# A change to a kernel

A Trainium2 kernel in raw Bass. Each change is traced through the code before it is run; then its result is given, and at the end why.

## The inputs

From the reference program:

~~~python
kernel_name = 'mk_xattn_ffn_d2_seqx_r4_28ab5e'
~~~

The reference program's inputs, by name, type and shape:

~~~text
x: float32 [4, 512, 256]
ctx_1024: float32 [4, 512, 256]
L0_xattn_Wq: float32 [256, 256]
L0_xattn_bq: float32 [256]
L0_xattn_Wk: float32 [256, 256]
L0_xattn_bk: float32 [256]
L0_xattn_Wv: float32 [256, 256]
L0_xattn_bv: float32 [256]
L0_xattn_Er: float32 [512, 16]
L0_ffn_ln1_w: float32 [256]
L0_ffn_ln1_b: float32 [256]
L0_ffn_ln2_w: float32 [256]
L0_ffn_ln2_b: float32 [256]
L0_ffn_Wqkv: float32 [256, 768]
L0_ffn_bqkv: float32 [768]
L0_ffn_Wo: float32 [256, 256]
L0_ffn_bo: float32 [256]
L0_ffn_gate_W: float32 [256, 8]
L0_ffn_fc1_w: float32 [8, 1024, 256]
L0_ffn_fc1_b: float32 [8, 1024]
L0_ffn_fc2_w: float32 [8, 256, 1024]
L0_ffn_fc2_b: float32 [8, 256]
L1_xattn_Wq: float32 [256, 16, 64]
L1_xattn_bq: float32 [16, 64]
L1_xattn_Wk: float32 [256, 16, 64]
L1_xattn_bk: float32 [16, 64]
L1_xattn_Wv: float32 [256, 16, 64]
L1_xattn_bv: float32 [16, 64]
L1_xattn_Wo: float32 [16, 64, 256]
L1_xattn_bo: float32 [256]
L1_ffn_router_w: float32 [16, 256]
L1_ffn_router_b: float32 [16]
L1_ffn_expert_w: float32 [16, 256, 256]
~~~

## The kernel

This version passes the check below. Parts that the changes do not touch are left out, as marked.

~~~python
from contextlib import ExitStack
import concourse.bass as bass
from concourse import mybir
ALU = mybir.AluOpType
ACT = mybir.ActivationFunctionType
AX = mybir.AxisListType
F32 = mybir.dt.float32
F32R = mybir.dt.float32r
BF16 = mybir.dt.bfloat16
I32 = mybir.dt.int32
P = 128
D = 256
DK = D // P
B, S = 4, 512
T = B * S
TB = T // P
RT = S // P
H0, DH0 = 16, 16
HG = P // DH0
IT = P // HG
VW0 = DH0 + 1
# ... lines 22 to 31 left out
LOW = -3e38
NT0 = TOP0 * T // P + E0 - 1
NTAB = TB + E0 * E0 + NT0 + E0
HQ = 4
# ... lines 36 to 55 stand in the diff
for _n in range(B + 3):
    T_USES += [("t", _n, _k) for _k in range(DK) if _n < B]
    T_USES += [("w", 2 * (_n - 1) + _i) for _i in range(2) if 0 <= _n - 1 < B]
    T_USES += [("i",)] * (_n == 1)
    T_USES += [("n", _n - 2, _k) for _k in range(DK) if 0 <= _n - 2 < B]
    T_USES += [("g", _n - 3)] * (_n >= 3)
T_USES += [("g", B - 1)] * (("g", B - 1) not in T_USES)
T_AT = {use: i for i, use in enumerate(T_USES)}
# ... lines 64 to 67 left out
    for before, tb in zip(order, order[1:]):
# ... lines 69 to 71 left out
def head_of(g, j):
    return g // 2 * 2 * HQ + 2 * j + g % 2
def columns_of(g):
    return slice(g // 2 * P, g // 2 * P + P), slice(DH0 * (g % 2), DH0 * (g % 2) + DH0)
NUA = RT * HQ // 2
A_USES = [("l", 0), ("l", 1), ("q", 0), ("k", 0), ("q", 1)] + [("v", _t) for _t in range(RT)] + [("l", 2), ("l", 3)]
for _n in range(NJ + 1):
    A_USES += [("k", (_n + 1) // 2)] * (_n % 2 == 1 and _n + 1 < NJ)
    A_USES += [("h", _n // 2 - 3)] * (_n in (8, 12, 16))
    A_USES += [("q", (_n + 4) // 2)] * (_n % 2 == 0 and _n + 4 < NJ)
    A_USES += [("h", (_n - 7) // 2)] * (_n in (7, 11, 15))
    A_USES += [("v", _n + RT)] * (_n < TB - RT)
    A_USES += [("l", _i) for _i in range(4, TB // 2)] * (_n == 0)
    A_USES += [("p", _n - 1), ("o", _n - 1)] * (_n >= 1)
A_AT = {use: i for i, use in enumerate(A_USES)}
A_W = {use: i for i, use in enumerate([_u for _u in A_USES if _u[0] != "p"])}
A_GROUPS, A_UPTO, A_BY = [], [], {"act": 0, "dve": 0}
for _t in range(NJ * NUA):
    _r, _pr = divmod(_t % NUA, 2)
    for _js in ([(0, 1)] if _r < 2 else [(0,), (1,)]):
        _who = "act" if (_r, _pr) == (3, 0) else "dve"
        A_BY[_who] += 1
        A_GROUPS.append((_t, _js, _who, A_BY[_who]))
    A_UPTO.append(len(A_GROUPS))
# ... lines 96 to 134 left out
LOW_AT = {_use: _i for _i, _use in enumerate(LOWS)}
WH_AT = {_use: _i for _i, _use in enumerate([_use for _use in LOWS if _use[0] not in "kq"])}
RH_AT = {_use: _i for _i, _use in enumerate([_use for _use in LOWS if _use[0] in "kq"])}
# ... lines 138 to 143 left out
for _name, _n in [("bq0", 2), ("bk0", 2), ("ln1w", 2), ("ln1b", 2), ("ln2w", 2), ("ln2b", 2), ("bqkv", 6),
                  ("bq1", HP), ("bk1", HP)]:
    COLS[_name] = _at
    _at += _n
NCOLS = _at
def build(nc, A, out):
    with ExitStack() as ctx:
        sem = lambda name: ctx.enter_context(nc.semaphore(name))
        base = nc.sbuf_base + 31 & ~31
        at = [base]
        def region(nbytes):
            o = at[0]
            at[0] += nbytes + 31 & ~31
            assert at[0] <= nc.sbuf_usable_end, at[0]
            return o
        def place(name, shape, dt, o=None):
            n = 1
            for s in shape[1:]:
                n *= s
            nbytes = n * (2 if dt == BF16 else 4)
            return nc.alloc_sbuf_tensor_at(name, shape, dt, offset=region(nbytes) if o is None else o)
        KB = 1024
# ... lines 166 to 168 left out
        rR1 = region(32 * KB)
        NT = place("NT", [P, DK, T], F32)
        rVE = region(TB * H0 * VW0 * 4)
        rPT = region(28 * KB)
        rPb = region(8 * KB)
        rW0 = region(6 * KB)
        rWF = region(8 * KB)
        rQS = region(8 * KB)
# ... lines 177 to 180 left out
        ON = place("ON", [P, TB, D], F32, rR1 + 16 * KB)
        EN = [place(f"EN{r}", [P, HQ, P * r + P], F32, rQB + KB * r * (r + 1)) for r in range(RT)]
# ... lines 183 to 185 left out
        SR = [place(f"SR{r}", [P, HQ, P * r + P], F32, rR1 + KB * r * (r + 1)) for r in range(RT)]
        SN = [place(f"SN{i}", [P, S], F32, rR1 + 20 * KB + 2 * KB * i) for i in range(6)]
        PTa = [[place(f"PTa{i}_{r}", [P, HQ, P * r + P], F32, rPT + 20 * KB * i + KB * r * (r + 1)) for r in range(RT)]
               for i in range(2)]
        WAq = place("WAq", [P, DK, D], F32, rWF)
        WAk = place("WAk", [P, DK, D], F32, rWF + 2 * KB)
        WAv = place("WAv", [P, DK, D], F32, rQS)
        Ka = [place(f"Ka{i}", [P, S], F32, o) for i, o in enumerate((rQS + 2 * KB, rQS + 4 * KB, rWF + 6 * KB))]
        ErP = [place("ErP0", [P, S], F32, rQS + 6 * KB), place("ErP1", [P, S], F32, rWF + 4 * KB)]
        tmpA = [place(f"tmpA{i}", [P, RT, HQ * DH0], F32, rnrm + KB * i) for i in range(2)]
        bpad = place("bpad", [P, 2, 16], F32)
        hmask = place("hmask", [P, 2], F32)
        bq0s = place("bq0s", [P, 2], F32)
        WFs = place("WFs", [P, DK, 2 * D], F32, rWF)
# ... lines 200 to 211 stand in the diff
                enumerate((rQB + 30 * KB, rQB + 31 * KB, rW0 + 4 * KB, rW0 + 5 * KB))]
        sdh = place("sdh", [P, 2, TB], F32)
        rsh = place("rsh", [P, 2, TB], F32)
        eps2_c = place("eps2_c", [P, 1], F32)
        EW = place("EW", [P, E0, (DK * F0 + FK * D)], F32, rQB)
        assert rPT + 16 * KB >= rQB + E0 * 16 * KB
        NM = place("NM", [P, TB, D], F32, rPT + 16 * KB)
        xin = [place(f"xin{i}", [P, D], F32, rW0 + KB * i) for i in range(2)]
        ysb = [place(f"ysb{i}", [P, D], F32, rW0 + 2 * KB + KB * i) for i in range(2)]
        xT = place("xT", [P, DK, P], F32, rW0 + 4 * KB)
        W1c = [place(f"W1c{i}", [P, DK * F0], F32, rPT + 16 * KB + 8 * KB * i) for i in range(2)]
        hT = [place(f"hT{i}", [P, FK, P], F32, rWF + 4 * KB * i) for i in range(2)]
        B1 = place("B1", [P, FK, E0], F32)
        b1c = [place(f"b1c{i}", [P, FK], F32) for i in range(2)]
        rconst = place("rconst", [P, 2 * P], F32, rWF)
        rtab = place("rtab", [P, NTAB], F32, rWF + KB)
        pick = place("pick", [P, NT0, E0], F32, rWF + 2 * KB)
        iota = place("iota", [P, P], F32, rWF + 6 * KB)
        none = place("none", [P, E0], F32, rWF + 7 * KB + 256)
        thr = place("thr", [P, NT0], F32, rWF + 6 * KB + 512)
        above = place("above", [P, TOP0, TB, NT0], BF16, rWF + KB * 7 // 2)
        high = place("high", [P, TB], F32, rWF + 7 * KB)
        low = [place(f"low{i}", [P, TB], F32, rWF + 7 * KB + 64 + 64 * i) for i in range(TOP0)]
        idcol = place("idcol", [P, 1], F32, rWF + 7 * KB + 192)
        picks = place("picks", [P, 8, P], BF16, rnrm)
        marks = place("marks", [P, TOP0, TB, 2, NT0], BF16, rW0)
# ... lines 238 to 240 left out
        msk = place("msk", [P, TB, E0], F32, rPT + 34 * KB)
        rk = place("rk", [P, TB + 1, E0], F32, rPT + 35 * KB)
# ... lines 243 to 249 left out
        YP0 = [place(f"YP0_{b}", [P, RT, D], F32, o) for b, o in
               enumerate((rQB + 16 * KB, rPT + 16 * KB, rR1 + 24 * KB, rR1 + 28 * KB))]
        halves = lambda name, shape, o, size: (place(name + "h", shape, F32R, o), place(name + "l", shape, F32R, o + size),
                                               place(name, shape, F32, o + size))
        WK = [halves(f"WK{i}", [P, DK, P], rR1 + 2 * KB * i, KB) for i in range(2)]
        WQ = [halves(f"WQ{i}", [P, DK, P], rR1 + 4 * KB + 2 * KB * i, KB) for i in range(2)]
        WV = halves("WV", [P, DK, VG * P], rR1 + 8 * KB, 4 * KB)
        WKX = place("WKX", [P, DK, (NK0 - 1) * P], F32, rR1 + 8 * KB)
        KX = [place(f"KX{i}", [P, S], F32, rR1 + 16 * KB + 2 * KB * i) for i in range(NK0 - 1)]
        NTH = [place("NTH0", [P, S], F32R, rmask), place("NTH1", [P, S], F32R, rdump)]
        NTL = place("NTL", [P, DK, T], F32R, rR1 + 32 * KB)
        WO1 = place("WO1", [P, 8, D], F32, rR1 + 24 * KB)
        CT = [halves(f"CT{i}", [P, DK, S], rKT + 8 * KB * i, 4 * KB) for i in range(2)]
        KH = [place(f"KH{i}", [P, S], F32R, rR1 + 16 * KB + 2 * KB * i) for i in range(2)]
        QH = [place(f"QH{i}", [P, S], F32R, rR1 + 20 * KB + 2 * KB * i) for i in range(2)]
        KL = [place(f"KL{i}", [P, S], F32R, rPT + 24 * KB + 2 * KB * i) for i in range(2)]
        QL = [place(f"QL{i}", [P, S], F32R, rPT + 20 * KB + 2 * KB * i) for i in range(2)]
        PT1 = [place(f"PTb{i}", [P, 2, RT, S], F32, rQB + 16 * KB * i) for i in range(2)]
        O1T = [place("O1T0", [P, HP, S], F32, rPT), place("O1T1", [P, HP, S], F32, rVE)]
        K1 = [place(f"K1_{i}", [P, S], F32, rPT + 24 * KB + 2 * KB * i) for i in range(2)]
        Q1 = [place(f"Q1_{i}", [P, S], F32, rPT + 20 * KB + 2 * KB * i) for i in range(2)]
        V1 = [place(f"V1_{i}", [P, VG, P], F32, rQS + 2 * KB * i if i < 4 else rPT + 16 * KB + 2 * KB * (i - 4))
              for i in range(NV1)]
        P1 = [place(f"P1_{i}", [P, 2, S], F32, (rPb if i < 2 else rWF) + 4 * KB * (i % 2)) for i in range(4)]
# ... lines 274 to 276 left out
        rows1 = place("rows1", [P, H1 * DH1 + D], F32, rW0)
        WE = place("WE", [P, E1, DK, D], F32, rQB)
        WE0 = place("WE0", [P, 2, DK, D], F32, rW0)
# ... lines 280 to 304 left out
        PD = [ctx.enter_context(nc.psum_tensor(f"PS{i}", [P, 2, 512], F32)) for i in range(4)]
        PS = [PD[i // 2][:, i % 2, :] for i in range(8)]
        SB, TRA = PS[2:5], PS[5:7]
        TR1, OUT1, GB = PS[4:6], PS[6], PS[7]
        STB, MB = PS[4:7], PS[7]
        HQ8 = P // HQ
# ... lines 311 to 339 left out
        ln_sem = {t: {k: sem(f"ln{t}_{k}") for k in ("var", "sd", "nrm")} for t in range(5)}
# ... lines 341 to 344 left out
        a_w = [[sem(f"a_rel_written{i}_{r}") for r in range(RT)] for i in range(2)]
# ... lines 346 to 370 left out
        f_max = sem("f_max")
        f_st = sem("f_scores_transposed")
        f_ex = sem("f_exp")
        f_ca = sem("f_causal")
# ... lines 375 to 377 left out
        f_mr = sem("f_bank_read")
# ... lines 379 to 415 left out
        s_ws = sem("moe1_weights_split")
        SUMS = sums_order(list(range(TB)))
        def keys_of(m):
            return KX[m - 2] if 2 <= m <= NK0 else K1[m % 2]
# ... lines 420 to 425 stand in the diff
            sp.dma_start(X[:, 0:RT], tokens[:, 0:RT]).then_inc(ld["x0"], 16)
            sp.dma_start(idf[:], A["ident"]).then_inc(ld["const"], 16)
            sp.dma_start(cols[:], A["cols"]).then_inc(ld["const"], 16)
            sp.dma_start(WAq[:], A["wq0T"].rearrange("(k p) n -> p k n", p=P)).then_inc(ld["w0"], 16)
            sp.wait_ge(s_erz, 2)
            for j in range(HQ):
                for e in range(2):
                    o = HQ8 * j + DH0 * e
                    sp.dma_start(ErP[e][o:o + DH0, :], A["ErT"]).then_inc(ld["er"], 16)
# ... lines 435 to 438 left out
            for i, r in enumerate(("bv0", "bvf", "bof")):
# ... lines 440 to 450 left out
            def rel_read(n, r):
                w = HQ * (P * r + P)
                if n:
                    sp.wait_ge(a_tt, (n - 1) * NSU + HQ * r + HQ)
# ... lines 455 to 483 left out
            sp.wait_ge(f_st, NJ * NUF)
# ... lines 485 to 491 left out
            sp.wait_ge(f_mr, M_AT["ot", NJ - 1] + 1)
# ... lines 493 to 566 left out
        def _(pool):
# ... lines 568 to 571 left out
            nc.gpsimd.memset(maskw[:], 0.0).then_inc(s_causal, 1)
            pool.wait_ge(s_causal, 1)
            nc.gpsimd.affine_select(maskw[:, S - P:], maskw[:, S - P:], [[-1, P]], ALU.is_ge, -1e30, base=0,
                                    channel_multiplier=1).then_inc(s_causal, 1)
            def rel_mask(n, r):
                pool.wait_ge(a_r[r], 16 * (n + 1))
                diag = SR[r][:, :, r * P:r * P + P]
                nc.gpsimd.affine_select(diag, diag, [[0, HQ], [-1, P]], ALU.is_ge, -1e30, base=0, channel_multiplier=1)\
                    .then_inc(a_pl, 1)
            def add_to_x(n):
                b, g = divmod(n, HGS)
                pool.wait_ge(a_mr, A_AT["o", n] + 1)
                half, d = columns_of(g)
                x = X[:, b * RT:b * RT + RT, half].rearrange("p r (j w) -> p r j w", j=HQ)[:, :, :, d]
                nc.gpsimd.tensor_tensor(x, x, tmpA[n % 2][:].rearrange("p r (j d) -> p r j d", d=DH0), ALU.add)\
# ... lines 587 to 594 left out
            def residual_h(tb):
                pool.wait_ge(ln_sem["h"]["nrm"], RT * (tb // RT) + RT)
                nc.gpsimd.tensor_scalar(Hs[:, tb], X[:, tb], mv[:, tb, 0:1], rsh[:, 0, tb:tb + 1], ALU.subtract, ALU.mult)\
                    .then_inc(s_hs, 1)
                pool.wait_ge(s_hs, tb + 1)
                nc.gpsimd.tensor_tensor(Hs[:, tb], Hs[:, tb], rows0[:, 2], ALU.add).then_inc(s_hb, 1)
# ... lines 601 to 613 stand in the diff
            pool.wait_ge(s_nm, 16 * B)
            pool.wait_ge(s_inv, 3)
            for j in range(NT0):
                if j >= 2:
# ... lines 618 to 639 left out
            def add_bias(tb):
                pool.wait_ge(ln_sem[3]["nrm"], tb + 1)
                nc.gpsimd.tensor_tensor(X[:, tb], X[:, tb], rows1[:, H1 * DH1:], ALU.add).then_inc(s_xb, 1)
# ... lines 643 to 678 left out
        def _(pe):
            mm = nc.tensor.matmul
# ... lines 681 to 723 left out
            def scores_a(n, u):
                r, pr = divmod(u, 2)
# ... lines 726 to 750 left out
            def transposes_a(t):
# ... lines 752 to 754 left out
                for i in range(A_UPTO[t - 1] if t else 0, A_UPTO[t]):
                    if i >= 2:
                        _, _, who, k = A_GROUPS[i - 2]
# ... lines 758 to 794 left out
            def keep_warm(count):
                for _ in range(count):
                    mm(PD[2][:, 0, 0:P], idf[:], idf[:], start=True, stop=True)
# ... lines 798 to 804 left out
            pe.wait_ge(ld["er"], 32 * HQ)
# ... lines 806 to 848 left out
                        out_to_tokens_a(n - 1)
            def bank_f(use):
                if M_AT[use]:
                    pe.wait_ge(f_mr, M_AT[use])
# ... lines 853 to 885 stand in the diff
                    rows_mm.then_inc(f_nat, 1)
            def values_f(n):
                bank_f(("p", n))
# ... lines 889 to 899 stand in the diff
            def other_f(use):
                bank = bank_f(use)
                if use[0] == "hk":
                    _, b, half = use
                    last = keys_h(bank, b, half)
                elif use[0] == "h":
                    last = tokens_h(use[1])
                else:
                    _, b, x = use
                    for i in range(2):
                        tb = b * RT + 2 * x + i
                        last = project(bank[:, i * D:i * D + D], lambda k: NT[:, k, tb * P:tb * P + P], lambda k: WFv[:, k, :], D)
                last.then_inc(f_mw, 1)
            def max_to_rows(n):
                bank_f(("mx", n))
                pe.wait_ge(f_max, n * NSU + NSU)
                for r in range(RT):
                    last = nc.tensor.transpose(MB[:, r * P:r * P + P], MX[n % 2][:, r, :], idf[:])
                last.then_inc(f_mw, 1)
            def out_to_tokens(n):
                bank_f(("ot", n))
                for r in range(RT):
                    last = nc.tensor.transpose(MB[:, r * P:r * P + P], OS[n % 2][:, r * P:r * P + P], idf[:])
                last.then_inc(f_mw, 1)
            pe.wait_ge(f_mz, 1)
            pe.wait_ge(f_hr, 2)
            pe.wait_ge(a_tt, NJ * NSU)
            pe.wait_ge(a_mr, len(A_USES))
            pe.wait_ge(ld["wvo"], 32)
            for g in range(AHEAD):
# ... lines 930 to 955 stand in the diff
                bank = t_free(pe, ("t", b, k))
                for q in range(RT):
                    last = nc.tensor.transpose(bank[:, q * P:q * P + P], ON[:, b * RT + q, k * P:k * P + P], idf[:])
                last.then_inc(t_write(("t", b, k)), 1)
# ... lines 960 to 967 left out
            def counts_t():
                bank = t_free(pe, ("i",))
                pe.wait_ge(ld["route"], 32)
                mm(bank[:, 0:P], rconst[:, P:], rconst[:, 0:P], start=True, stop=True, skip_group_check=True)
                mm(bank[:, P:P + 1], rconst[:, 0:P], rconst[:, P:P + 1], start=True, stop=True, skip_group_check=True)\
                    .then_inc(t_write(("i",)), 1)
                pe.wait_ge(s_none, 1)
                mm(PS[4][:, 0:(TB + 1) * E0].rearrange("p (t e) -> p t e", e=E0), rconst[:, P:],
                   none[:].unsqueeze(1).to_broadcast([P, TB + 1, E0]), start=True, stop=False, skip_group_check=True)
# ... lines 977 to 982 left out
            def gate_t(b):
# ... lines 984 to 986 left out
                for q in range(RT):
                    t = slice((b * RT + q) * P, (b * RT + q + 1) * P)
                    for k in range(DK):
                        last = mm(bank[:, q * E0:q * E0 + E0], NT[:, k, t], GW[:, k, :], start=(k == 0), stop=(k == DK - 1),
                                  skip_group_check=True)
                last.then_inc(t_write(("g", b)), 1)
            def ranks_t(b):
                pe.wait_ge(s_rt["mask"], b + 1)
                of = lambda t0, t1: PS[4][:, t0 * E0:t1 * E0]
                mm(of(RT * b, RT * b + RT), rconst[:, 0:P], msk[:, RT * b:RT * b + RT, :].rearrange("p t e -> p (t e)"),
                   start=False, stop=False, skip_group_check=True)
                for tb in range(RT * b, RT * b + RT):
                    last = mm(of(tb + 1, TB + 1).rearrange("p (t e) -> p t e", e=E0), rconst[:, P:],
                              msk[:, tb:tb + 1, :].to_broadcast([P, TB - tb, E0]), start=False, stop=(tb == TB - 1),
# ... lines 1001 to 1007 stand in the diff
                for k in range(DK):
                    if n < B:
                        attended_t(n, k)
# ... lines 1011 to 1023 left out
            def keep_busy(count):
                for _ in range(count):
                    mm(PS[6], idf[:], idf[:].unsqueeze(1).to_broadcast([P, RT, P]), start=True, stop=True)
            keep_busy(3)
            for g in range(TOP0 * TB):
# ... lines 1029 to 1032 left out
                mm(PS[5][:, 0:2 * NT0], picks[:, g % 8, :], marks[:, i, tb].rearrange("p c j -> p (c j)"), start=(g == 0),
# ... lines 1034 to 1041 left out
            def down(j, s, e):
                pe.wait_ge(s_e["hT"], j + 1)
                for f in range(FK):
                    o = DK * F0 + f * D
                    last = mm(PS[5][:, 0:D], hT[s][:, f, :], EW[:, bass.ds(e, 1), o:o + D].rearrange("p e d -> p (e d)"),
                              start=(f == 0), stop=(f == FK - 1))
                last.then_inc(s_e["yp"], 1)
            def moe0_tile(j, s, xin_count, first=False, last=False):
# ... lines 1050 to 1055 left out
                for f in range(FK):
                    for k in range(DK):
                        o = k * F0 + f * P
                        ins = mm(PS[1 + 2 * s + f // 4][:, f % 4 * P:f % 4 * P + P], W1c[s][:, o:o + P], xT[:, k, :],
                                 start=(k == 0), stop=(k == DK - 1), skip_group_check=True)
# ... lines 1061 to 1322 left out
        def _(act):
# ... lines 1324 to 1328 left out
            def tokens_a(i):
                act.wait_ge(a_mw, A_W["l", i] + 1)
                af(NT[:, :, 2 * i * P:2 * (i + 1) * P], MB[:].rearrange("p (k t) -> p k t", k=DK), ACT.Copy).then_inc(a_mr, 1)
            def rel_copy_first(n, r):
                q, w = n * RT + r, P * r + P
                act.wait_ge(a_e, q + 1)
                to = PTa[1][r] if n else EN[r]
                af(to[:, 0:2, :], PD[2 * q % 3][:, :, 0:w], ACT.Copy).then_inc(a_en, 1)
            def queries_a(m):
                act.wait_ge(a_mw, A_W["q", m] + 1)
                af(QPa[m % 3][:], MB[:], ACT.Identity, scale=DH0 ** -0.5, bias=bq0s[:, m % 2:m % 2 + 1])\
                    .then_inc(a_mr, 1)
            def keys_a(m):
                act.wait_ge(a_mw, A_W["k", m] + 1)
                for e in range(2):
                    last = af(Ka[(2 * m + e) % 3][:], MB[:], ACT.Identity, scale=hmask[:, e:e + 1],
                              bias=bpad[:, e, 2 + m % 2:3 + m % 2])
                last.then_inc(a_mr, 1)
            def rel_copy(n, u):
                r, pr = divmod(u, 2)
                act.wait_ge(a_e, 2 * RT + (n - 2) * NUA + u + 1)
                if pr == 0:
                    held = 0 if n == 2 else n - 1
                    act.wait_ge(a_w[held % 2][r], 16 * (held // 2 + 1))
                h = 2 * (1 - pr)
                af(EN[r][:, h:h + 2, :], PD[0][:, :, 0:P * r + P], ACT.Copy).then_inc(a_en, 1)
            def exp_a(n, u):
                w, ku = P * (u // 2) + P, n * NSU + 2 * u
                for i in range(2):
                    act.wait_ge(a_tt, ku + i + 1)
                    sn = SN[(ku + i) % 6][:, 0:w]
                    af(sn, sn, ACT.Exp, bias=nm[:, (ku + i) % 16:(ku + i) % 16 + 1], scale=-1.0).then_inc(a_ex, 1)
            def weights_a(t):
                n, u = divmod(t, NUA)
                r, pr = divmod(u, 2)
                for i in range(A_UPTO[t - 1] if t else 0, A_UPTO[t]):
                    _, js, who, _ = A_GROUPS[i]
                    if who == "act":
# ... lines 1367 to 1371 left out
                        j = 2 * pr + js[0]
                        af(PTa[n % 2][r][:, j:j + len(js), :], TRA[i % 2][:, 0:len(js) * (r + 1) * P], ACT.Copy)\
                            .then_inc(a_pt[who], 1)
            def copy_out_a(n):
# ... lines 1376 to 1378 left out
                af(OSa[n % 2][:], MB[:], ACT.Copy).then_inc(a_mr, 1)
            def sqrt_h(b):
# ... lines 1381 to 1383 left out
                af(sdh[:, 1, t], mv[:, t, 1], ACT.Sqrt, scale=1.0 + LN_EPS, bias=eps2_c[:, 0:1])\
                    .then_inc(ln_sem["h"]["sd"], 1)
            def tokens_h(i):
                for k in range(DK):
                    w, bcol = COLS["ln1w"] + k, COLS["ln1b"] + k
                    last = af(NT[:, k, 2 * i * P:2 * (i + 1) * P], MB[:, 2 * k * P:2 * (k + 1) * P], ACT.Identity,
                              scale=cols[:, w:w + 1], bias=cols[:, bcol:bcol + 1])
# ... lines 1391 to 1394 left out
            def keys_h(bank, b, half):
                for e in range(2):
                    last = af(KP[:, 2 * half + e, b * S:b * S + S], bank[:], ACT.Identity, scale=hmask[:, e:e + 1],
                              bias=bpad[:, e, 14 + half:15 + half])
                return last
# ... lines 1400 to 1406 stand in the diff
            tokens_a(0)
            tokens_a(1)
            act.wait_ge(s_bp, 3)
            queries_a(0)
# ... lines 1411 to 1420 left out
            for n in range(NJ + 1):
                for u in range(NUA):
# ... lines 1423 to 1446 left out
                    if n == NJ and u == 3:
                        act.wait_ge(a_tt, (NJ - 1) * NSU + 2 * HQ)
                        act.wait_ge(f_hw, 2)
                        queries_h(PS[1], 0).then_inc(f_hr, 1)
                    if n < NJ:
# ... lines 1452 to 1459 stand in the diff
                    return
                act.wait_ge(f_mw, M_W[use] + 1)
                last = tokens_h(use[1]) if use[0] == "h" else keys_h(MB, use[1], use[2])
# ... lines 1463 to 1474 stand in the diff
                if n >= 2:
                    act.wait_ge(f_mw, M_W["ot", n - 2] + 1)
# ... lines 1477 to 1496 stand in the diff
            def sqrt_t(b):
                act.wait_ge(ln_sem[2]["var"], b + 1)
                t = slice(RT * b, RT * b + RT)
                af(sd[:, t], mv[:, t, 1], ACT.Sqrt, bias=eps_c[:, 0:1]).then_inc(ln_sem[2]["sd"], 1)
            def normalised_t(b):
                bank = t_written(act, ("n", b, 0))
                w, bcol = COLS["ln2w"], COLS["ln2b"]
                af(NT[:, 0, b * S:b * S + S], bank[:], ACT.Identity, scale=cols[:, w:w + 1], bias=cols[:, bcol:bcol + 1])\
# ... lines 1505 to 1513 left out
            def tokens(j):
                act.wait_ge(s_e["xt"], j + 1)
                for k in range(DK):
                    w, bcol = COLS["ln2w"] + k, COLS["ln2b"] + k
                    last = af(xT[:, k, :], PS[0][:, k * P:k * P + P], ACT.Identity, scale=cols[:, w:w + 1],
# ... lines 1519 to 1571 left out
            def keys_c(m, bank=GB):
                act.wait_ge(c_gw, G_AT["k", m] + 1)
                c = COLS["bk1"] + m % HP
                af(keys_of(m)[:], bank[:], ACT.Identity, bias=cols[:, c:c + 1]).then_inc(c_gr, 1)
# ... lines 1576 to 1613 left out
            def router_exp(i, t0, t1):
                act.wait_ge(s_rt["in"], i + 2)
                af(lg2[:, t0:t1, 0:E1], lg2[:, t0:t1, 0:E1], ACT.Exp).then_inc(s_rt["exp"], 1)
            keys_c(0)
            act.wait_ge(s_rt["in"], 1)
            af(lg2[:, :, 0:E0], lg2[:, :, 0:E0], ACT.Exp).then_inc(s_rt["exp"], 1)
# ... lines 1620 to 1690 left out
        def _(dve):
# ... lines 1692 to 1697 left out
            v.memset(VE[:, :, :, DH0:VW0], 1.0).then_inc(s_init, 1)
            v.memset(lg[:], LOW).then_inc(s_init, 1)
# ... lines 1700 to 1715 left out
            def rel_copy_first(n, r):
                q, w = n * RT + r, P * r + P
                dve.wait_ge(a_e, q + 1)
                to = PTa[1][r] if n else EN[r]
                v.tensor_copy(to[:, 2:4, :], PD[(2 * q + 1) % 3][:, :, 0:w]).then_inc(a_end, 1)
# ... lines 1721 to 1725 left out
            v.tensor_scalar(bq0s[:], cols[:, COLS["bq0"]:COLS["bq0"] + 2], DH0 ** -0.5, None, ALU.mult).then_inc(s_bp, 1)
# ... lines 1727 to 1729 left out
            for e in range(2):
                v.tensor_scalar(bpad[:, e, 14:16], bpad[:, e, 14:16], hmask[:, e:e + 1], -1.0, ALU.add, ALU.add)                    .then_inc(s_bp, 1)
# ... lines 1732 to 1746 left out
            def values_a(tb):
                dve.wait_ge(a_mw, A_W["v", tb] + 1)
                v.tensor_tensor(VE[:, tb, :, 0:DH0], MB[:, 0:D].rearrange("p (h d) -> p h d", d=DH0),
                                rows0[:, 0].rearrange("p (h d) -> p h d", d=DH0), ALU.add).then_inc(a_mr, 1)
            def row_max_a(n, u):
                r, pr = divmod(u, 2)
# ... lines 1753 to 1762 left out
            def weights_a(t):
                n, u = divmod(t, NUA)
                r, pr = divmod(u, 2)
                for i in range(A_UPTO[t - 1] if t else 0, A_UPTO[t]):
                    _, js, who, _ = A_GROUPS[i]
                    if who == "dve":
# ... lines 1769 to 1773 left out
                        j, m = 2 * pr + js[0], len(js)
# ... lines 1775 to 1777 left out
            def outputs_a(n):
# ... lines 1779 to 1781 left out
                o = MB[:].rearrange("p (r j w) -> p r j w", r=RT, w=HQ8)
                rc = rec16[:].rearrange("p (r j) -> p r j", r=RT)
                v.reciprocal(rc, o[:, :, :, DH0]).then_inc(a_rc, 1)
                dve.wait_ge(a_rc, n + 1)
                v.tensor_tensor(tmpA[n % 2][:].rearrange("p r (j d) -> p r j d", d=DH0), o[:, :, :, 0:DH0],
                                rc.unsqueeze(3).to_broadcast([P, RT, HQ, DH0]), ALU.mult).then_inc(a_mr, 1)
            def stats_h(b):
                dve.wait_ge(a_x, HGS * b + HGS)
# ... lines 1790 to 1795 left out
            def normalise_h(i):
                b, x = divmod(i, 2)
                if x == 0:
                    t = slice(RT * b, RT * b + RT)
                    dve.wait_ge(ln_sem["h"]["sd"], b + 1)
                    link(v.reciprocal(rsh[:, :, t], sdh[:, :, t]))
                if b:
                    dve.wait_ge(a_mw, A_W["h", i - 2] + 1)
                for tb in (2 * i, 2 * i + 1):
                    v.tensor_scalar(nrmh[tb % 4][:], X[:, tb], mv[:, tb, 0:1], rsh[:, 1, tb:tb + 1], ALU.subtract, ALU.mult)\
                        .then_inc(ln_sem["h"]["nrm"], 1)
# ... lines 1807 to 1810 left out
            for n in range(NJ + 2):
                for u in range(NUA):
# ... lines 1813 to 1825 left out
                    if n in (6, 10, 14) and u in (6, 7):
                        normalise_h((n - 6) // 2 + u - 6)
            for i in range(2):
                last = v.memset(MX[i][:], 0.0)
            last.then_inc(f_mz, 1)
            dve.wait_ge(f_mz, 1)
# ... lines 1832 to 1851 stand in the diff
                o = MB[:].rearrange("p (r j w) -> p r j w", r=RT, w=HQ8)
                rc = rec16[:].rearrange("p (r j) -> p r j", r=RT)
                v.reciprocal(rc, o[:, :, :, DH0]).then_inc(f_rc, 1)
                dve.wait_ge(f_rc, n + 1)
                half, d = columns_of(hg)
                on = ON[:, b * RT:b * RT + RT, half].rearrange("p r (j w) -> p r j w", j=HQ)[:, :, :, d]
                v.tensor_tensor(on, o[:, :, :, 0:DH0], rc.unsqueeze(3).to_broadcast([P, RT, HQ, DH0]), ALU.mult)\
                    .then_inc(f_mr, 1)
            def values_h(use):
                if use[0] != "hv":
                    return
                _, b, x = use
                dve.wait_ge(f_mw, M_W[use] + 1)
                tb = b * RT + 2 * x
                v.tensor_tensor(VE[:, tb:tb + 2, :, 0:DH0], MB[:].rearrange("p (t h d) -> p t h d", t=2, d=DH0),
                                rows0[:, 1].rearrange("p (h d) -> p h d", d=DH0).unsqueeze(1).to_broadcast([P, 2, H0, DH0]),
# ... lines 1868 to 1894 stand in the diff
                h = Hs[:, 2 * i:2 * i + 2].rearrange("p t d -> p (t d)")
                v.tensor_tensor(h, bank[:], h, ALU.add).then_inc(t_read(("w", i)), 1)
            def stats_t(b):
                for i in (2 * b, 2 * b + 1):
# ... lines 1899 to 1911 left out
            def normalised_t(b):
                bank = t_written(dve, ("n", b, 1))
                w, bcol = COLS["ln2w"] + 1, COLS["ln2b"] + 1
                v.tensor_scalar(NT[:, 1, b * S:b * S + S], bank[:], cols[:, w:w + 1], cols[:, bcol:bcol + 1], ALU.mult,
                                ALU.add).then_inc(t_read(("n", b, 1)), 1)
# ... lines 1917 to 1922 left out
            def two_largest_t(b):
# ... lines 1924 to 1931 left out
                link(v.memset(top[:, t, TOP0:8], LOW))
                for tb in range(RT * b, RT * b + RT):
                    last = v.match_replace(lg2[:, tb, 0:E0 + 8], top[:, tb, :], lg[:, tb, 0:E0 + 8], LOW)
# ... lines 1935 to 1950 left out
            def top_mask(width, k, t0=0, t1=TB):
# ... lines 1952 to 1954 left out
                link(v.memset(top[:, t0:t1, k:8], LOW))
                for tb in range(t0, t1):
                    last = v.match_replace(lg2[:, tb, 0:width + 8], top[:, tb, :], lg[:, tb, 0:width + 8], LOW)
# ... lines 1958 to 2008 left out
            def outputs(j, s, stored):
# ... lines 2010 to 2013 left out
                v.tensor_tensor(ysb[s][:], PS[5][:, 0:D], bias, ALU.add).then_inc(s_e["ys"], 1)
# ... lines 2015 to 2094 left out
            def queries_c(m):
                dve.wait_ge(c_gw, G_AT["q", m] + 1)
                c = COLS["bq1"] + m % HP
                v.tensor_scalar(Q1[m % 2][:], GB[:], cols[:, c:c + 1], DH1 ** -0.5, ALU.add, ALU.mult).then_inc(c_gr, 1)
            def values_c(i, bank=GB):
                dve.wait_ge(c_gw, G_AT["v", i] + 1)
                p = i // RT * VG % HP
                v.tensor_tensor(V1[i % NV1][:], bank[:].rearrange("p (g d) -> p g d", g=VG),
                                rows1[:, p * P:p * P + VG * P].rearrange("p (g d) -> p g d", g=VG), ALU.add).then_inc(c_gr, 1)
            def negmax_c(s):
# ... lines 2105 to 2107 left out
                v.tensor_reduce(nm1[:, s % 4, :], PD[s % 2][:], AX.X, ALU.max, negate=True).then_inc(c_max, 1)
# ... lines 2109 to 2123 left out
            def add_out(i):
                dve.wait_ge(s_xb, i + 1)
                dve.wait_ge(c_gw, G_AT["o", i] + 1)
                v.tensor_tensor(X[:, i], GB[:, 0:D], X[:, i], ALU.add).then_inc(c_gr, 1)
# ... lines 2128 to 2145 left out
            def logits_d(b):
                dve.wait_ge(c_gw, G_AT["g", b] + 1)
                v.tensor_tensor(lg[:, RT * b:RT * b + RT, 0:E1], GB[:, 0:RT * E1].rearrange("p (t e) -> p t e", e=E1),
                                rb_row[:].unsqueeze(1).to_broadcast([P, RT, E1]), ALU.add).then_inc(c_gr, 1)
            def gates_d(i, t0, t1):
# ... lines 2151 to 2170 left out
                for tb in range(t0, t1):
                    v.tensor_scalar(X[:, tb], X[:, tb], gC[:, tb:tb + 1], None, ALU.add).then_inc(s_gc, 1)
# ... lines 2173 to 2182 left out
            def sums_0(tb, o):
# ... lines 2184 to 2188 left out
                v.scalar_tensor_tensor(X[:, tb], PS[tb % 8][:, o * D:o * D + D], gat[:, tb, o:o + 1], X[:, tb],
                                       ALU.mult, ALU.add).then_inc(s_m1, 1)
# ... lines 2191 to 2301 left out
            def turn(eq, i, last=False):
                for tb, o in SUMS:
# ... lines 2304 to 2308 left out
                    v.scalar_tensor_tensor(X[:, tb], PS[tb % 8][:, o * D:o * D + D],
                                           gat_flat[:, bass.ds(4 * eq + 2 * i + tb * E1 + o, 1)], X[:, tb],
                                           ALU.mult, ALU.add).then_inc(s_m1, 1)
# ... lines 2312 to 2367 left out
~~~

## The check

Each version is built for the chip and then run in the instruction-level simulator with its race detector on. The run must end, and the outputs must be finite and agree with the reference within bounds. A version can fail by a data race, a semaphore race, a deadlock, NaN or inf, wrong values, a read of memory that it has not written, or a refusal by the build. The simulator fills memory that was never written with NaN and refuses most reads of bytes that still belong to an earlier tile.

## Change 1, to the kernel above

~~~diff
--- before.py
+++ after.py
@@ -36,20 +36,27 @@
 HGS = H0 // HQ
 NJ = B * HGS
 NSU = RT * HQ
-NUF = RT * HQ // 2
-AHEAD = NUF + 4
-F_ROWS = (1, 1, 0, 0, 3, 3, 2, 2)
-Q_STEP, P_STEP, OT_STEP, MX_STEP = 0, 2, 4, 6
-H_STEP1 = {0: ("hv", 0, 0), 1: ("hk", 1, 1), 3: ("hv", 1, 1), 5: ("hk", 2, 1), 7: ("hv", 2, 1), 9: ("hk", 3, 1),
-           11: ("hv", 3, 1)}
-H_STEP7 = {0: ("hk", 1, 0), 1: ("h", 6), 2: ("hv", 1, 0), 3: ("h", 7), 4: ("hk", 2, 0), 6: ("hv", 2, 0), 8: ("hk", 3, 0),
-           10: ("hv", 3, 0)}
-M_USES = [("hk", 0, 1), ("mx", 0)]
+F_KEYS = ((0,), (0,), (1, 3), (1, 3), (2,), (2,))
+NUF = len(F_KEYS)
+AHEAD = 2 * NUF
+F_AT = {0: 0, 1: 0, 2: 0, 3: S - P}
+F_ORDER = (0, 1, 3, 2)
+F_MAXES = [0]
+for _cs in F_KEYS:
+    F_MAXES.append(F_MAXES[-1] + 2 * len(_cs))
+NQB = 6
+FILL_STEP, P_STEP, Q_STEP, MX_STEP = 0, 1, 2, 4
+FILL = {0: ("hv", 0, 0), 1: ("hk", 1, 1), 2: ("hv", 1, 0), 3: ("hv", 1, 1), 4: ("hk", 2, 0), 5: ("hk", 2, 1),
+        6: ("hv", 2, 0), 7: ("hv", 2, 1), 8: ("hk", 3, 0), 9: ("hk", 3, 1), 10: ("hv", 3, 0), 11: ("hv", 3, 1)}
+MORE = {(0, 1): ("hv", 0, 1), (0, 3): ("hk", 1, 0), (1, 3): ("h", 6), (3, 3): ("h", 7)}
+def ot_step(n):
+    return 5 if n % 2 else 3
+M_USES = [("hk", 0, 1), ("q", 1), ("mx", 0)]
 for _n in range(NJ + 1):
-    M_USES += [("q", (_n + 2) // 2)] * (_n % 2 == 0 and _n + 2 < NJ)
-    M_USES += [H_STEP1.get(_n)] * (_n in H_STEP1) + [("p", _n - 1)] * (_n >= 1) + [("hv", 0, 1)] * (_n == 0)
-    M_USES += [("ot", _n - 1)] * (_n >= 1) + [("mx", _n + 1)] * (_n + 1 < NJ)
-    M_USES += [H_STEP7.get(_n)] * (_n in H_STEP7)
+    M_USES += [FILL.get(_n)] * (_n in FILL) + [("p", _n - 1)] * (_n >= 1) + [("hv", 0, 1)] * (_n == 0)
+    M_USES += [("q", (_n + 3) // 2)] * (_n % 2 == 1 and _n + 3 < NJ) + [MORE.get((_n, 3))] * ((_n, 3) in MORE)
+    M_USES += [("ot", _n - 1)] * (_n >= 1 and ot_step(_n) == 3) + [("mx", _n + 1)] * (_n + 1 < NJ)
+    M_USES += [("ot", _n - 1)] * (_n >= 1 and ot_step(_n) == 5)
 M_AT = {use: i for i, use in enumerate(M_USES)}
 M_W = {use: i for i, use in enumerate([_u for _u in M_USES if _u[0] != "p"])}
 T_USES = []
@@ -200,12 +207,13 @@
         WFv = place("WFv", [P, DK, D], F32, rQS)
         WO = place("WO", [P, DK, D], F32, rQS + 2 * KB)
         KP = place("KP", [P, HGS, T], F32, rQB)
-        QP = [place(f"QP{i}", [P, S], F32, rR1 + 2 * KB * i if i < 3 else rQS + 4 * KB) for i in range(4)]
+        QP = [place(f"QP{i}", [P, S], F32, o) for i, o in
+              enumerate((rR1, rR1 + 2 * KB, rR1 + 4 * KB, rQS + 4 * KB, rQS + 6 * KB, rW0))]
         MX = [place(f"MX{i}", [P, RT, P], F32, rR1 + 6 * KB + 2 * KB * i) for i in range(2)]
         OS = [place(f"OS{i}", [P, S], F32, rR1 + 10 * KB + 2 * KB * i) for i in range(2)]
         rmask, rdump = region(2 * KB), region(2 * KB)
         maskw = place("maskw", [P, S], F32, rmask)
-        PTf = [[place(f"PTf{i}_{c}", [P, HQ, S - c * P], F32, rPT + 20 * KB * i + KB * c * (9 - c)) for c in range(RT)]
+        PTf = [[place(f"PTf{i}_{c}", [P, HQ, w], F32, rPT + 20 * KB * i + 8 * KB * c) for c, w in enumerate((S, S, S // 2))]
                for i in range(2)]
         dump = [place("dump0", [P, S], F32, rdump), place("dump1", [P, S], F32, rnrm + 2 * KB)]
         nrmh = [place(f"nrmh{i}", [P, D], F32, o) for i, o in
@@ -420,6 +428,10 @@
         def key_query_loads(m):
             return sum(16 if 2 <= i <= NK0 else 32 for i in range(m % 2, m + 1, 2))
         block = ctx.enter_context(nc.Block())
+        def weights_f(n, c):
+            return PTf[n % 2][min(c, 4 - c)][:, :, F_AT[c]:F_AT[c] + S - c * P]
+        def max_count(g):
+            return g // NUF * NSU + F_MAXES[g % NUF]
         @block.sync
         def _(sp):
             tokens = A["x"].rearrange("(t p) d -> p t d", p=P)
@@ -601,13 +613,13 @@
             pool.wait_ge(ld["rows0"], 48)
             pool.wait_ge(a_mw, A_W["k", NJ // 2 - 1] + 1)
             for n in range(NJ):
-                for c in range(RT):
-                    pool.wait_ge(f_ex, n * NSU + HQ * c + HQ)
-                    diag = PTf[n % 2][c][:, :, 0:P]
+                for i, c in enumerate(F_ORDER):
+                    pool.wait_ge(f_ex, 2 * (n * NUF + max(u for u in range(NUF) if c in F_KEYS[u]) + 1))
+                    diag = weights_f(n, c)[:, :, 0:P]
                     nc.gpsimd.affine_select(diag, diag, [[0, HQ], [1, P]], ALU.is_ge, 0.0, base=0, channel_multiplier=-1)\
                         .then_inc(f_ca, 1)
-                    if n >= 2 and c % 2 == 1 and 2 * n - 4 + c // 2 < TB:
-                        residual_h(2 * n - 4 + c // 2)
+                    if n >= 2 and i % 2 == 1 and 2 * n - 4 + i // 2 < TB:
+                        residual_h(2 * n - 4 + i // 2)
             for tb in range(TB):
                 t_done(pool, ("w", tb // 2))
                 nc.gpsimd.tensor_tensor(X[:, tb], X[:, tb], Hs[:, tb], ALU.add).then_inc(s_xh, 1)
@@ -853,33 +865,34 @@
                 return MB
             def scores_f(s):
                 n, u = divmod(s, NUF)
-                c, pr = divmod(u, 2)
                 g = s + AHEAD
-                m, i = divmod(g, NUF)
-                w = P * F_ROWS[i] + P
+                m, pr = g // NUF, u % 2
                 if s >= 0:
                     if u == 0:
                         pe.wait_ge(f_mr, M_AT["mx", n] + 1)
                     if s >= 1:
                         pe.wait_ge(f_ex, 2 * s - 1)
                 if m < NJ:
-                    if i == 0 and m // 2:
+                    if u == 0 and m // 2:
                         pe.wait_ge(f_mr, M_AT["q", m // 2] + 1)
-                    if i == 0 and m % 2 == 0 and m:
+                    if u == 0 and m % 2 == 0 and m:
                         pe.wait_ge(f_mr, M_AT["hk", m // HGS, m % HGS // 2] + 1)
                     if g >= 2:
-                        pe.wait_ge(f_max, 2 * g - 2)
-                for x in range(2):
-                    if s >= 0:
-                        b, hg = divmod(n, HGS)
-                        o = HQ8 * (2 * pr + x)
-                        keys_mm = mm(STB[(2 * s + x) % 3][:, 0:S - c * P], KP[o:o + HQ8, hg, b * S + c * P:b * S + c * P + P],
-                                     QP[n % 4][o:o + HQ8, c * P:S], start=True, stop=True)
-                    if m < NJ:
-                        b, hg = divmod(m, HGS)
-                        o, r = HQ8 * (2 * (1 - pr) + x), F_ROWS[i]
-                        rows_mm = mm(PD[g % 2][:, x, 0:w], QP[m % 4][o:o + HQ8, r * P:r * P + P],
-                                     KP[o:o + HQ8, hg, b * S:b * S + w], start=True, stop=True)
+                        pe.wait_ge(f_max, max_count(g - 1))
+                for c in F_KEYS[u]:
+                    w, at = S - c * P, F_AT[c]
+                    for x in range(2):
+                        if s >= 0:
+                            b, hg = divmod(n, HGS)
+                            o = HQ8 * (2 * pr + x)
+                            keys_mm = mm(STB[(2 * s + x) % 3][:, at:at + w],
+                                         KP[o:o + HQ8, hg, b * S + c * P:b * S + c * P + P],
+                                         QP[n % NQB][o:o + HQ8, c * P:S], start=True, stop=True, skip_group_check=True)
+                        if m < NJ:
+                            b, hg = divmod(m, HGS)
+                            o, r = HQ8 * (2 * (1 - pr) + x), RT - 1 - c
+                            rows_mm = mm(PD[g % 2][:, x, at:at + w], QP[m % NQB][o:o + HQ8, r * P:r * P + P],
+                                         KP[o:o + HQ8, hg, b * S:b * S + w], start=True, stop=True, skip_group_check=True)
                 if s >= 0:
                     keys_mm.then_inc(f_st, 1)
                 if m < NJ:
@@ -889,11 +902,11 @@
                 b, hg = divmod(n, HGS)
                 if hg == 0:
                     pe.wait_ge(f_mr, M_AT["hv", b, 1] + 1)
-                for c in range(RT):
-                    pe.wait_ge(f_ca, n * RT + c + 1)
+                for i, c in enumerate(F_ORDER):
+                    pe.wait_ge(f_ca, n * RT + i + 1)
                     for j in range(HQ):
                         last = mm(MB[HQ8 * j:HQ8 * j + VW0, c * P:S], VE[:, b * RT + c, head_of(hg, j), :],
-                                  PTf[n % 2][c][:, j, :], start=(c == 0), stop=(c == RT - 1), skip_group_check=True)
+                                  weights_f(n, c)[:, j, :], start=(i == 0), stop=(i == RT - 1), skip_group_check=True)
                 last.then_inc(f_pv, 1)
             def queries_f(m):
                 queries_h(bank_f(("q", m)), m).then_inc(f_mw, 1)
@@ -930,26 +943,30 @@
                 scores_f(g - AHEAD)
                 if g == 2:
                     other_f(("hk", 0, 1))
+                if g == 5:
+                    queries_f(1)
                 if g == NUF + 1:
                     max_to_rows(0)
             for n in range(NJ + 1):
                 for u in range(NUF):
                     if n < NJ:
                         scores_f(n * NUF + u)
-                    if u == Q_STEP and n % 2 == 0 and n + 2 < NJ:
-                        queries_f((n + 2) // 2)
-                    if u == 1 and n in H_STEP1:
-                        other_f(H_STEP1[n])
+                    if u == FILL_STEP and n in FILL:
+                        other_f(FILL[n])
                     if u == P_STEP and n:
                         values_f(n - 1)
-                    if u == 3 and n == 0:
+                    if u == 1 and n == 0:
                         other_f(("hv", 0, 1))
-                    if u == OT_STEP and n:
+                    if u == Q_STEP and n % 2 == 1 and n + 3 < NJ:
+                        queries_f((n + 3) // 2)
+                    if u == 3 and (n, u) in MORE:
+                        other_f(MORE[n, u])
+                    if u == 3 and n and ot_step(n) == u:
                         out_to_tokens(n - 1)
                     if u == MX_STEP and n + 1 < NJ:
                         max_to_rows(n + 1)
-                    if u == 7 and n in H_STEP7:
-                        other_f(H_STEP7[n])
+                    if u == 5 and n and ot_step(n) == u:
+                        out_to_tokens(n - 1)
             def attended_t(b, k):
                 pe.wait_ge(f_max, NJ * NSU)
                 pe.wait_ge(f_mr, M_AT["ot", RT * b + RT - 1] + 1)
@@ -1001,7 +1018,7 @@
                               skip_group_check=True)
                 if b == B - 1:
                     last.then_inc(s_rank, 1)
-            pe.wait_ge(f_ex, NJ * NSU)
+            pe.wait_ge(f_ex, 2 * NJ * NUF)
             pe.wait_ge(ld["late"], 64)
             pe.wait_ge(ld["route"], 32)
             for n in range(B + 3):
@@ -1400,7 +1417,7 @@
             def queries_h(bank, m):
                 half = m % 2
                 for e in range(2):
-                    last = af(QP[(2 * m + e) % 4][:], bank[:], ACT.Identity, scale=hmask[:, e:e + 1],
+                    last = af(QP[(2 * m + e) % NQB][:], bank[:], ACT.Identity, scale=hmask[:, e:e + 1],
                               bias=bpad[:, e, 12 + half:13 + half])
                 return last
             sqrt_a(0, 0, RT)
@@ -1452,8 +1469,8 @@
                         exp_a(n, u)
             def queries_f(m):
                 act.wait_ge(f_mw, M_W["q", m] + 1)
-                if m >= 2:
-                    act.wait_ge(f_st, (2 * m - 2) * NUF)
+                if 2 * m >= NQB:
+                    act.wait_ge(f_st, (2 * m + 2 - NQB) * NUF)
                 queries_h(MB, m).then_inc(f_mr, 1)
             def other_f(use):
                 if use[0] == "hv":
@@ -1463,12 +1480,12 @@
                 last.then_inc(f_mr, 1)
             def exp_f(s):
                 n, u = divmod(s, NUF)
-                c, pr = divmod(u, 2)
                 act.wait_ge(f_st, s + 1)
                 if u == 0 and n >= 2:
                     act.wait_ge(f_pv, n - 1)
                 for x in range(2):
-                    af(PTf[n % 2][c][:, 2 * pr + x, :], STB[(2 * s + x) % 3][:, 0:S - c * P], ACT.Exp, scale=DH0 ** -0.5)\
+                    to = PTf[n % 2][u // 2]
+                    af(to[:, 2 * (u % 2) + x, :], STB[(2 * s + x) % 3][:, 0:to.shape[2]], ACT.Exp, scale=DH0 ** -0.5)\
                         .then_inc(f_ex, 1)
             def copy_out(n):
                 act.wait_ge(f_pv, n + 1)
@@ -1477,20 +1494,21 @@
                 af(OS[n % 2][:], MB[:], ACT.Copy).then_inc(f_mr, 1)
             act.wait_ge(a_x, NJ)
             other_f(("hk", 0, 1))
+            queries_f(1)
             for n in range(NJ + 1):
                 for u in range(NUF):
                     if u == P_STEP + 1 and n:
                         copy_out(n - 1)
                     if n < NJ:
                         exp_f(n * NUF + u)
-                    if u == 1 and n in H_STEP1:
-                        other_f(H_STEP1[n])
-                    if u == 7 and n in H_STEP7:
-                        other_f(H_STEP7[n])
-                    if n == 0 and u == 6:
+                    if u == FILL_STEP and n in FILL:
+                        other_f(FILL[n])
+                    if n == 0 and u == 5:
                         sqrt_h(B - 1)
-                    if u == Q_STEP and n % 2 == 0 and n + 2 < NJ:
-                        queries_f((n + 2) // 2)
+                    if u == Q_STEP and n % 2 == 1 and n + 3 < NJ:
+                        queries_f((n + 3) // 2)
+                    if u == 3 and (n, u) in MORE:
+                        other_f(MORE[n, u])
             def attended_t(b, k):
                 bank = t_written(act, ("t", b, k))
                 af(NT[:, k, b * S:b * S + S], bank[:], ACT.Copy).then_inc(t_read(("t", b, k)), 1)
@@ -1832,20 +1850,21 @@
             dve.wait_ge(s_causal, 2)
             def row_max(g):
                 m, i = divmod(g, NUF)
-                r, pr = F_ROWS[i], 1 - i % 2
-                w, o = P * r + P, DH0 * (1 - m % 2)
+                pr, o = 1 - i % 2, DH0 * (1 - m % 2)
                 if i == 0 and m >= 2:
                     dve.wait_ge(f_mw, M_W["mx", m - 2] + 1)
                 dve.wait_ge(f_nat, g + 1)
-                for x in range(2):
-                    k, at = 2 * g + x, HQ8 * (2 * pr + x) + o
-                    if k >= 2:
-                        dve.wait_ge(f_max, k - 1)
-                    v.tensor_tensor_reduce(dump[k % 2][:, 0:w], PD[g % 2][:, x, 0:w], maskw[:, S - w:S], 1.0, LOW, ALU.add,
-                                           ALU.max, MX[m % 2][:, r, at:at + 1]).then_inc(f_max, 1)
+                for y, c in enumerate(F_KEYS[i]):
+                    r, w, c0 = RT - 1 - c, S - c * P, F_AT[c]
+                    for x in range(2):
+                        k, at = max_count(g) + 2 * y + x, HQ8 * (2 * pr + x) + o
+                        if k >= 2:
+                            dve.wait_ge(f_max, k - 1)
+                        v.tensor_tensor_reduce(dump[k % 2][:, 0:w], PD[g % 2][:, x, c0:c0 + w], maskw[:, S - w:S], 1.0, LOW,
+                                               ALU.add, ALU.max, MX[m % 2][:, r, at:at + 1]).then_inc(f_max, 1)
             def queries_with_max(n):
                 dve.wait_ge(f_mw, M_W["mx", n] + 1)
-                v.tensor_tensor(QP[n % 4][:], MB[:], QP[n % 4][:], ALU.add).then_inc(f_mr, 1)
+                v.tensor_tensor(QP[n % NQB][:], MB[:], QP[n % NQB][:], ALU.add).then_inc(f_mr, 1)
             def outputs_f(n):
                 b, hg = divmod(n, HGS)
                 dve.wait_ge(f_mw, M_W["ot", n] + 1)
@@ -1868,27 +1887,29 @@
                                 ALU.add).then_inc(f_mr, 1)
             for g in range(AHEAD):
                 row_max(g)
-                if g == NUF + 1:
+                if g == NUF + 2:
                     queries_with_max(0)
             for n in range(NJ + 1):
                 for u in range(NUF):
                     g = n * NUF + u + AHEAD
                     if g < NJ * NUF:
                         row_max(g)
-                    if u == 1 and n in H_STEP1:
-                        values_h(H_STEP1[n])
-                    if u == 3 and n == 0:
+                    if u == FILL_STEP and n in FILL:
+                        values_h(FILL[n])
+                    if u == 1 and n == 0:
                         values_h(("hv", 0, 1))
-                    if u == OT_STEP and n:
+                    if u == 3 and (n, u) in MORE:
+                        values_h(MORE[n, u])
+                    if u == 3 and n and ot_step(n) == u:
                         outputs_f(n - 1)
                     if u == MX_STEP and n + 1 < NJ:
                         queries_with_max(n + 1)
-                    if u == 7 and n in H_STEP7:
-                        values_h(H_STEP7[n])
-                    if n == 0 and u == 5:
+                    if u == 5 and n and ot_step(n) == u:
+                        outputs_f(n - 1)
+                    if n == 0 and u == 4:
                         stats_h(B - 1)
-                    if n == 1 and u in (3, 5):
-                        normalise_h(2 * B - 2 + (u - 3) // 2)
+                    if n == 1 and u in (1, 4):
+                        normalise_h(2 * B - 2 + u // 4)
             def out_projection_t(i):
                 bank = t_written(dve, ("w", i))
                 dve.wait_ge(s_hb, TB)
~~~

### Trace

1. Hunks in order.
- Constants: `NUF` becomes 6 and `AHEAD` 12. `F_KEYS` packs key blocks 1 and 3 into one unit. `M_USES`, the bank-MB schedule, is rebuilt.
- Placement: `QP` grows from 4 to 6 tensors, the new ones at `rQS + 6 * KB` and `rW0`. `PTf` becomes three tensors per parity.
- `weights_f` and `max_count` are added. Pool's select follows `F_ORDER`.
- PE: `scores_f` has an inner loop over `F_KEYS[u]`, and `values_f` and the step order are new.
- `attended` phase: wait `f_ex` for `2 * NJ * NUF`.
- ACT: `queries_h` is modulo `NQB`; `queries_f`, `exp_f` and the step order change.
- DVE: `row_max`, `queries_with_max` and the step order change.

2. Counts. HGS = 4, NJ = 16, NSU = 16. `F_MAXES` = [0, 2, 4, 8, 12, 14, 16], so each group still gives 16 `f_max` increments, as `pe.wait_ge(f_max, n * NSU + NSU)` needs. `f_st` reaches 96, as sync's unchanged `NJ * NUF` expects. `f_ex` gets two per unit, 192 in all, matching the new wait. These agree.

3. PSUM banks. At s, PE writes `STB[(2 * s + x) % 3]` after `f_ex >= 2 * s - 1`. The earlier users of those two banks are exps 2s-3 and 2s-2, both covered by count 2s-1. For u = 2, c = 1 fills columns 0..383 and c = 3 fills 384..511; each is one start-and-stop matmul on its own columns, so the bits cleared by the second do no harm. ACT reads all 512, all written. For u = 4 the width is 256, equal to S - 2P. `PD[g % 2]` is rewritten after `max_count(g - 1)`, which counts every maximum through g-2. Closed.

4. MB order. In n = 0 PE issues hv00, hv01, hk10, mx1; in n = 1 it issues hk11, p0, q2, h6, mx2, ot0; in n = 2 hv10, p1, ot1, mx3. `M_USES` gives the same sequences. In warm-up PE issues hk01, q1, mx0, and ACT takes hk01 then q1. DVE takes mx0 after `row_max(8)`; PE's mx0 needs 16 maxima, supplied by g = 0..5. No cycle appears.

5. Pool. For c = 3, `max u` is 3, so the wait is `2 * (6n + 4)`, which covers both pairs. For c = 2 it is `2 * (6n + 6)`. `weights_f(n, 3)` is `PTf[n % 2][1][:, :, 384:512]`. PE's `f_ca` counts follow the same `F_ORDER`. Matched.

6. Do the new tensors share live bytes? Regions are bump-allocated, and the lines stand together: `rPT = region(28 * KB)`, `rPb = region(8 * KB)`, `rW0 = region(6 * KB)`. All are multiples of 32 bytes, so rPb = rPT + 28 KiB and rW0 = rPT + 36 KiB.
`PTf[1][c]` starts at rPT + 20 KiB + 8c KiB. For c = 2 that is rPT + 36 KiB, with 4 heads x 256 x 4 bytes = 4 KiB, covering rPT + 36..40 KiB, that is rW0..rW0 + 4 KiB.
`QP5` is `[P, S]` F32 at rW0: 2 KiB, rW0..rW0 + 2 KiB. So QP5 columns 0..255 are head 0 of `PTf[1][2]`, and columns 256..511 are head 1. Before the change PTf[1] also ended at rW0 + 4 KiB, but QP had nothing there, and nrmh starts at rW0 + 4 KiB. The overlap is exact and new. `QP4` at rQS + 6 KiB clears WO, which ends at rQS + 4 KiB, and QP3, which ends at rQS + 6 KiB.

7. Are the two lives disjoint in time? QP5 serves groups 5 and 11. `queries_f(2)` writes QP4 and QP5 on ACT at n = 1, u = 2, because `2 * m >= NQB` is 4 >= 6, false, and Q_STEP is 2. Then `exp_f` for n = 1, u = 4 (s = 10) writes `PTf[1][2]` heads 0 and 1, on top of QP5. PE first reads QP5 as rows of m = 5 at s = 18 (n = 3, u = 0), when it holds exponentials and Pool's masked diagonal. Those bytes are finite, so the maxima and scores of group 5 come from the wrong data. No later `queries_f` rewrites QP5 before group 5 is used: m = 3 writes QP0 and QP1, m = 4 writes QP2 and QP3, and m = 5, which writes QP4 and QP5, waits for `f_st` (12 - 6) * 6 = 36, the end of group 5.

8. Is there also an access that nothing orders? Take s = 22 (n = 3, u = 4, c = 2). In `scores_f`, g = 34, m = 5, r = 1. The issue order for x = 0, 1 is keys, rows, keys, rows. `keys_mm.then_inc(f_st, 1)` sits on the second keys matmul, while the second `rows_mm` still follows and reads `QP[5][o:o + HQ8, 128:256]`. ACT runs `act.wait_ge(f_st, s + 1)`, that is 23, and then writes `PTf[1][2][:, 0, :]`, the bytes of QP5 columns 0..255, on all partitions. The other wait, `f_pv` for n >= 2, applies only at u = 0. So a PE read and an ACT write of the same bytes have no wait between them. The Trainium skill's PSUM page says that matmuls complete in program order and that an increment attached to an engine instruction fires at that instruction's completion; the increment here therefore covers only matmuls up to the second keys one, and not the rows matmul behind it.

9. Could that pair be ordered another way? PE's `f_nat` increment sits on `rows_mm`, but ACT's `exp_f` waits only `f_st` there. DVE waits `f_nat` for its maximum, and ACT waits on nothing of DVE's before this exp. At s = 23, `f_ex >= 45` orders only the later rows reads behind head 0's exp. The pair stays open in every schedule; how far it overlaps in time depends on timing.

10. Remaining QP reuse. m = 3 writes QP0 and QP1 after `f_st >= 12`, the end of groups 0 and 1. The last keys matmul of group 1 carries that count, and rows of m = 0, 1 were read in warm-up. `queries_with_max(5)` at n = 4 follows `values_f(3)` on PE through `f_mw`. These close.

11. Weighing. The QP5 overlap with `PTf[1][2]` is certain. It gives an unordered PE read and ACT write at s = 22, and again for group 11 at n = 9, and it also gives wrong scores in group 5. The race detector meets its case inside the run, while the value comparison comes at the end. The forecast is a data race, with wrong values as the fallback.

Verdict before the run: it fails with a data race (chance of passing: 3 in 100).

### Result

The version read memory that it had not written, or went out of bounds.

~~~text
RuntimeError: Attempt to read data for sbuf tensor QP5_105 (id: 62) accessed memory that's potentially conflicting with
  - PTf1_2_116 (line 171, 
~~~

## Trying a fix

Steps 6 and 7 found it: the message refuses a read of QP5_105, whose bytes at `rW0` PTf1_2_116 shares; its text is cut after line 171. QP5 needs 2 KiB untouched through groups 5 and 11. Printed placements leave `rR1 + 14 * KB` free between OS and ON.

~~~diff
--- before.py
+++ after.py
@@ -209,5 +209,5 @@
         KP = place("KP", [P, HGS, T], F32, rQB)
         QP = [place(f"QP{i}", [P, S], F32, o) for i, o in
-              enumerate((rR1, rR1 + 2 * KB, rR1 + 4 * KB, rQS + 4 * KB, rQS + 6 * KB, rW0))]
+              enumerate((rR1, rR1 + 2 * KB, rR1 + 4 * KB, rQS + 4 * KB, rQS + 6 * KB, rR1 + 14 * KB))]
         MX = [place(f"MX{i}", [P, RT, P], F32, rR1 + 6 * KB + 2 * KB * i) for i in range(2)]
         OS = [place(f"OS{i}", [P, S], F32, rR1 + 10 * KB + 2 * KB * i) for i in range(2)]
~~~

QP5 then covers rR1 + 14..16 KiB, after OS1 and before ON, so no exponential lands on it. The earlier owner there, SR3, is likely finished when ACT passes `a_x` at NJ, before QP5 is first written. No region grows. The remaining risk is a left-out placement or load using those bytes during this phase, or a second fault in the new step order that the refusal hid. A pass is the likelier outcome. Chance of passing: 83 in 100.

The patched version passed the check.

The pass confirms that `QP5` at `rR1 + 14 * KB` clears the refusal and the check finds no second fault behind it. It cures the fault: six QP tensors stay, no wait is added and nothing of the change is given up. That SR3's accesses are all over by `a_x` at NJ, and that no left-out line uses those bytes, rested on left-out lines. The patched version was not run on a chip.

## Why change 1 failed

The deciding rule comes from the stated check: most reads of bytes that still belong to an earlier tile are refused, and here the read is refused even though waits order it. The message gives no instruction; the code gives s = 18. There g = 30, m = 5, u = 0, and rows use `QP[5][o:o + HQ8, 384:512]`. PE has waited for `f_ex` 35, past the counts 21 and 22 of the overwrite at s = 10. A chip would be harmed too: by the code, group 5's queries would be exponentials.

The trace in hindsight. Step 11 ranked the outcomes wrongly. It says "The race detector meets its case inside the run, while the value comparison comes at the end", and so weighs only a race against a final comparison. The refusal comes at the read itself.

Step 7 had already put that read at s = 18, and the race in step 8 starts at s = 22. Comparing the two, with the wait `f_ex, 2 * s - 1` set against the counts of the overwrite, would have shown an ordered read of foreign bytes four units earlier. Step 7's sentence that the maxima and scores of group 5 come from the wrong data assumed that the read would be allowed.

No run reached the race in step 8, as the simulator stopped earlier. It needs the same overlap, so the patched version does not have it.

To carry over. When a change places a tensor at a fixed offset, compare its bytes and lifetime with every other tensor there. If one overwrites the other, find the first later read of the overwritten bytes through the overwritten tensor, with no rewrite of that tensor in between: if waits order it after the overwrite, and it is among the most reads that the check refuses, the forecast is a refused read, ahead of any later race on the same bytes.
